# A change to a kernel

A Trainium2 kernel in raw Bass. Each change is traced through the code before it is run; then its result is given, and at the end why.

## The inputs

From the reference program:

~~~python
kernel_name = 'mk_perceiver_d1_seqx_r8_d314b1'
~~~

The reference program's inputs, by name, type and shape:

~~~text
x: float32 [16, 32, 512]
ctx_4096: float32 [16, 512, 512]
L0_xattn_x1_scale: float32 [1]
L0_xattn_x1_zp: float32 [1]
L0_xattn_x2_scale: float32 [1]
L0_xattn_x2_zp: float32 [1]
L0_attn_wq: float32 [512, 512]
L0_attn_bq: float32 [512]
L0_attn_wk: float32 [512, 512]
L0_attn_bk: float32 [512]
L0_attn_wv: float32 [512, 512]
L0_attn_bv: float32 [512]
L0_attn_wl: float32 [512, 512]
L0_attn_bl: float32 [512]
L0_ffn_A_w: float32 [512, 512]
L0_ffn_B_w: float32 [512, 512]
L0_ffn_Wq_w: float32 [16, 512]
L0_ffn_keys: float32 [64, 16]
~~~

## The kernel

This version passes the check below. Parts that the changes do not touch are left out, as marked.

~~~python
from contextlib import ExitStack
import concourse.bass as bass
from concourse import mybir
ALU = mybir.AluOpType
ACT = mybir.ActivationFunctionType
AX_X = mybir.AxisListType.X
F32 = mybir.dt.float32
BF16 = mybir.dt.bfloat16
F16 = mybir.dt.float16
U8 = mybir.dt.uint8
U32 = mybir.dt.uint32
P = 128
Q = 32
LN_EPS = 1e-5
CENTER = 128.0
NEG = -3.0e38
TOP_K = 16
S = Q // 2
CUT = 26
E_SCALE = 16384.0
SCALING = 2.0
RAW_SLOTS = 4
U8_SLOTS = 4
BF_SLOTS = 4
def view(ap, offset, dims):
    return bass.AP(ap.tensor, ap.offset + offset, [ap.ap[0]] + dims)
def build(nc, x, ctx, quant_in, biases_in, wqT, wkT, wvT, aT, bT, wrT, keysT, out):
    NB, L, D = x.shape
    TILES = NB * L // P
    BPT = P // L
    KC = D // P
    E, RD = keysT.shape[1], keysT.shape[0]
    RANK = aT.shape[1] // E
    H = 32
    HD = D // H
    LW = L + 1
    assert L == Q and H == Q and HD == 16 and ctx.shape == (NB, D, D)
    with ExitStack() as stack:
        def sb(name, shape, dt=F32):
            return stack.enter_context(nc.sbuf_tensor(name, shape, dt))
        def ps(name, shape, dt=F32):
            return stack.enter_context(nc.psum_tensor(name, shape, dt))
        def sem(name):
            return stack.enter_context(nc.semaphore(name))
# ... lines 45 to 75 left out
        sem_q1T_ready = sem("q1T_ready")
# ... lines 77 to 83 left out
        sem_x1_ready = sem("x1_ready")
# ... lines 85 to 88 left out
        sem_h2_ready = sem("h2_ready")
        sem_h2_transposed = sem("h2_transposed")
# ... lines 91 to 120 left out
        sem_ln3_mean = sem("ln3_mean")
        sem_ln3_eps = sem("ln3_eps")
        sem_ln3_rstd = sem("ln3_rstd")
        sem_ln3_shift = sem("ln3_shift")
        sem_h3_ready = sem("h3_ready")
        sem_h3_transposed = sem("h3_transposed")
        sem_h3T_ready = sem("h3T_ready")
# ... lines 128 to 130 left out
        sem_r_copied = sem("r_copied")
# ... lines 132 to 141 left out
        sem_z_gated = sem("z_gated")
        sem_zg_transposed = sem("zg_transposed")
        sem_zgT_ready = sem("zgT_ready")
        sem_out_done = sem("out_done")
        sem_y_ready = sem("y_ready")
        ctx_in = [sem(f"ctx_in{i}") for i in range(RAW_SLOTS)]
        def words(t):
            return t[:, :].bitcast(U32)
        wq, wk, wv, wa, wb = (sb(n, [P, KC, D]) for n in ("wq", "wk", "wv", "wa", "wb"))
# ... lines 151 to 153 left out
        ident = sb("ident", [P, P])
# ... lines 155 to 162 left out
        x_sb = sb("x_sb", [P, TILES, D])
# ... lines 164 to 177 left out
        h2 = sb("h2", [P, D])
# ... lines 179 to 199 left out
        h3 = sb("h3", [P, D])
        h3T = sb("h3T", [P, KC, P])
# ... lines 202 to 210 left out
        zg = sb("zg", [P, D])
        zgT = sb("zgT", [P, KC, P])
# ... lines 213 to 219 left out
        ps_t1 = ps("ps_t1", [P, 512])
        ps_t = [ps_t0, ps_t1]
        PW = 2 * BPT * LW
# ... lines 223 to 227 left out
        def centred(n):
            by_vector = sum(m <= n for m in vector_centres)
            return (sem_ctx_bf, by_vector) if n in vector_centres else (sem_ctx_bf_pool, n + 1 - by_vector)
        def product_bank(step, tile):
            return (ps_a, ps_b)[(5 * tile + step) % 2]
        block = stack.enter_context(nc.Block())
        @block.sync
        def _(sp):
            def load_ctx(n):
                if n >= RAW_SLOTS:
                    sp.wait_ge(sem_ctx_u8, n - RAW_SLOTS + 1)
                sp.dma_start(raw[:, n % RAW_SLOTS, :], ctx_dram[n]).then_inc(ctx_in[n % RAW_SLOTS], 16)
            sp.dma_start(x_sb[:, 0, :], x_dram[:, 0, :]).then_inc(sem_x_in, 16)
            for n in range(BPT):
                load_ctx(n)
            sp.dma_start(x_sb[:, 1:, :], x_dram[:, 1:, :]).then_inc(sem_x_rest_in, 16)
            sp.dma_start(wq[:, :, :], chunked(wqT)).then_inc(sem_wq_in, 16)
            sp.dma_start(biases[:, :, :], biases_in.partition_broadcast(P)).then_inc(sem_biases_in, 16)
            sp.dma_start(wk[:, :, :], chunked(wkT)).then_inc(sem_wk_in, 16)
            sp.dma_start(wv[:, :, :], chunked(wvT)).then_inc(sem_wv_in, 16)
            for n in range(BPT, BPT + 4):
                load_ctx(n)
            sp.dma_start(wr[:, :, :], chunked(wrT)).then_inc(sem_router_in, 16)
            sp.dma_start(keys[:, :], keysT).then_inc(sem_router_in, 16)
            sp.dma_start(wa[:, :, :], chunked(aT)).then_inc(sem_a_in, 16)
            sp.dma_start(wb[:, :, :], chunked(bT)).then_inc(sem_b_in, 16)
            for n in range(BPT + 4, NB):
                load_ctx(n)
            for t in range(TILES):
                sp.wait_ge(sem_y_ready, t + 1)
                sp.dma_start(out_dram[:, t, :], x_sb[:, t, :]).then_inc(sem_y_out, 16)
            sp.wait_ge(sem_y_out, 16 * TILES)
        @block.gpsimd
        def _(pool):
            nc.gpsimd.memset(ident[:, :], 0.0).then_inc(sem_identity_mask, 1)
            pool.wait_ge(sem_identity_mask, 1)
            nc.gpsimd.affine_select(out=ident[:, :], in_=ident[:, :], compare_op=ALU.not_equal, fill=1.0, base=0,
                                    pattern=[[-1, P]], channel_multiplier=1).then_inc(sem_identity, 1)
            nc.gpsimd.memset(minus_half[:, :], -0.5).then_inc(sem_identity_mask, 1)
            pool.wait_ge(sem_identity, 1)
            nc.gpsimd.tensor_copy(ident_bf[:, :], ident[:, :]).then_inc(sem_identity_bf, 1)
            pool.wait_ge(sem_identity_mask, 2)
            nc.gpsimd.memset(q1T[:, :, :, :, L:LW], 1.0).then_inc(sem_ones_q1, 1)
            def rsqrt(norm, t, mean_sem, eps_sem, rstd_sem):
                pool.wait_ge(mean_sem, t + 1)
                nc.gpsimd.tensor_scalar(var_eps[:, norm, t:t + 1], mean_var[:, norm, t, 1:2], LN_EPS, None,
                                        ALU.add).then_inc(eps_sem, 1)
                pool.wait_ge(eps_sem, t + 1)
                nc.gpsimd.tensor_tensor(rstd[:, norm, t:t + 1], var_eps[:, norm, t:t + 1], minus_half[:, :],
                                        ALU.pow).then_inc(rstd_sem, 1)
            def center_ctx(n):
                if n >= NB:
                    return
                pool.wait_ge(sem_ctx_u8, n + 1)
                if n >= BF_SLOTS:
                    pool.wait_ge(sem_stage1_done, n - BF_SLOTS + 1)
                nc.gpsimd.tensor_scalar(cbf[:, n % BF_SLOTS, :, :], cu8[:, n % U8_SLOTS, :], -CENTER, 1.0,
                                        ALU.add, ALU.mult).then_inc(sem_ctx_bf_pool, 1)
            def take_hi(t, src, hi, hi_sem, rest_sem):
                pool.wait_ge(hi_sem, t + 1)
                nc.gpsimd.tensor_tensor(src, src, hi, ALU.subtract).then_inc(rest_sem, 1)
            def make_lo(t, rest, mid, lo, rest_sem, mid_sem, lo_sem):
                pool.wait_ge(rest_sem, t + 1)
                pool.wait_ge(mid_sem, t + 1)
                nc.gpsimd.tensor_tensor(lo, rest, mid, ALU.subtract).then_inc(lo_sem, 1)
            def finish_norm_3(t):
                rsqrt(2, t, sem_ln3_mean, sem_ln3_eps, sem_ln3_rstd)
                pool.wait_ge(sem_ln3_rstd, t + 1)
                nc.gpsimd.tensor_scalar(ln3_shift[:, t:t + 1], mean_var[:, 2, t, 0:1], rstd[:, 2, t:t + 1], -1.0,
                                        ALU.mult, ALU.mult).then_inc(sem_ln3_shift, 1)
            def residual_2(t):
                pool.wait_ge(sem_o_recip, t + 1)
                pool.wait_ge(sem_v_diag, 2 * BPT * (t + 1))
                nc.gpsimd.tensor_tensor(attn[:, :].rearrange("p (h d) -> p h d", d=HD), oT[:, :, 0:HD],
                                        view(o_recip[:, :], 0, [[1, H], [0, HD]]), ALU.mult).then_inc(sem_o_scaled, 1)
                pool.wait_ge(sem_o_scaled, t + 1)
                nc.gpsimd.tensor_tensor(x_sb[:, t, :], attn[:, :], x_sb[:, t, :], ALU.add).then_inc(sem_x2_ready, 1)
            heads = lambda ap: ap.rearrange("p (h d) -> p h d", d=HD)
            rsqrt(0, 0, sem_ln1_mean, sem_ln1_eps, sem_ln1_rstd)
# ... lines 307 to 311 left out
                rsqrt(0, t, sem_ln1_mean, sem_ln1_eps, sem_ln1_rstd)
            half_heads = [[HD * H // 2, 2], [HD, H // 2], [1, HD]]
            for t in range(TILES + 1):
                if t < TILES:
                    take_hi(t, heads(q_sb[:, :]), view(q_pack[:, :], 0, [[2 * Q, H], [2, HD]]), sem_q_hi, sem_q_rest)
                if t == TILES:
                    finish_norm_3(t - 1)
                    break
                make_lo(t, heads(q_sb[:, :]), view(q_pack[:, :], Q, [[2 * Q, H], [2, HD]]),
                        view(q_pack[:, :], 1, [[2 * Q, H], [2, HD]]), sem_q_rest, sem_q_mid, sem_q_lo)
                if t >= 1:
                    finish_norm_3(t - 1)
                take_hi(t, heads(k_sb[:, :]), view(k_pack[:, :], 0, [[2 * Q, H], [2, HD]]), sem_k_hi, sem_k_rest)
                make_lo(t, view(k_sb[:, :], 0, half_heads), view(k_pack[:, :], 1, [[H * Q, 2], [2 * Q, H // 2], [2, HD]]),
                        view(k_pack_lo[:, :], 2 * HD, [[1, 2], [2 * Q, H // 2], [2, HD]]),
                        sem_k_rest, sem_k_mid, sem_k_lo)
                if t == 0:
                    center_ctx(BPT)
# ... lines 330 to 342 left out
        def _(act):
            def quantise_x(t):
                act.wait_ge(sem_ln1_done, t + 1)
                if t == 0:
                    act.wait_ge(sem_recip, 1)
                if t >= 2:
                    act.wait_ge(sem_q1_ready, t - 1)
                nc.scalar.activation(h1_u8[:, t % 2, :], h1[:, t % 2, :], ACT.Identity, bias=sc_in[:, 1:2],
                                     scale=sc_recip[:, 0:1]).then_inc(sem_x_u8, 1)
            def quantise_ctx(n):
                if n >= NB:
                    return
                act.wait_ge(ctx_in[n % RAW_SLOTS], 16 * (n // RAW_SLOTS + 1))
                if n >= U8_SLOTS:
                    act.wait_ge(*centred(n - U8_SLOTS))
                nc.scalar.activation(cu8[:, n % U8_SLOTS, :], raw[:, n % RAW_SLOTS, :], ACT.Identity,
                                     bias=sc_in[:, 3:4], scale=sc_recip[:, 2:3]).then_inc(sem_ctx_u8, 1)
            def copy_h2T(t):
                act.wait_ge(sem_h2_transposed, t + 1)
                if t >= 1:
                    act.wait_ge(sem_v_done, t)
                nc.scalar.copy(h2T[:, :, :], ps_t1[:, :]).then_inc(sem_h2T_ready, 1)
            def hi_q(t):
                act.wait_ge(sem_q_biased, t + 1)
                if t >= 1:
                    act.wait_ge(sem_qT_ready, t)
                nc.scalar.copy(view(q_pack[:, :], 0, [[2 * Q, H], [Q + 1, 2], [2, HD]]),
                               view(q_sb[:, :], 0, [[HD, H], [0, 2], [1, HD]])).then_inc(sem_q_hi, 1)
            def mid_q(t):
                act.wait_ge(sem_q_rest, t + 1)
                nc.scalar.copy(view(q_pack[:, :], Q, [[2 * Q, H], [2, HD]]),
                               view(q_sb[:, :], 0, [[HD, H], [1, HD]])).then_inc(sem_q_mid, 1)
            def hi_k(t):
                act.wait_ge(sem_k_biased, t + 1)
                if t >= 1:
                    act.wait_ge(sem_eT_ready, 2 * t)
                    act.wait_ge(sem_kT_ready, 2 * t)
                nc.scalar.copy(view(k_pack[:, :], 0, [[2 * Q, H], [Q, 2], [2, HD]]),
                               view(k_sb[:, :], 0, [[HD, H], [0, 2], [1, HD]])).then_inc(sem_k_hi, 1)
            def hi_k_again(t):
                act.wait_ge(sem_k_hi, t + 1)
                nc.scalar.copy(view(k_pack_lo[:, :], 0, [[1, 2], [2 * Q, H // 2], [2, HD]]),
                               view(k_pack[:, :], 0, [[H * Q, 2], [2 * Q, H // 2], [2, HD]])).then_inc(sem_k_hi_again, 1)
            def mid_k(t):
                act.wait_ge(sem_k_rest, t + 1)
                nc.scalar.copy(view(k_pack[:, :], 1, [[2 * Q, H], [Q, 2], [2, HD]]),
                               view(k_sb[:, :], 0, [[HD, H], [0, 2], [1, HD]])).then_inc(sem_k_mid, 1)
            def hi_v(t):
                act.wait_ge(sem_v_biased, t + 1)
                if t >= 1:
                    act.wait_ge(sem_v_diag, 2 * BPT * t)
                nc.scalar.copy(view(v_pack[:, :], 0, [[2, D]]), v_sb[:, :]).then_inc(sem_v_hi, 1)
            def mid_v(t):
                act.wait_ge(sem_v_rest, t + 1)
                nc.scalar.copy(view(v_pack[:, :], 1, [[2, D]]), v_sb[:, :]).then_inc(sem_v_mid, 1)
            def exp_scores(t, part):
                half = slice(S * part, S * (part + 1))
                act.wait_ge(sem_s_shifted, 2 * t + part + 1)
                nc.scalar.activation(probs[:, half, :], probs[:, half, :], ACT.Exp,
                                     scale=HD ** -0.5).then_inc(sem_s_exp, 1)
                act.wait_ge(sem_s_exp, 2 * t + part + 1)
                act.wait_ge(sem_kT_ready, 2 * (t + 1))
                nc.scalar.activation(e_pack.rearrange("p (i h w) -> p i h w", h=H, w=2)[:, half, :, 0],
                                     probs[:, half, :], ACT.Copy, scale=E_SCALE).then_inc(sem_e_hi, 1)
            def apply_norm_3(t):
                act.wait_ge(sem_ln3_shift, t + 1)
                if t >= 1:
                    act.wait_ge(sem_h3_transposed, t)
                nc.scalar.activation(h3[:, :], x_sb[:, t, :], ACT.Identity, bias=ln3_shift[:, t:t + 1],
                                     scale=rstd[:, 2, t:t + 1]).then_inc(sem_h3_ready, 1)
            def copy_h3T(t):
                act.wait_ge(sem_h3_transposed, t + 1)
                if t >= 1:
                    act.wait_ge(sem_z_done, t)
                nc.scalar.copy(h3T[:, :, :], ps_t1[:, :]).then_inc(sem_h3T_ready, 1)
            def copy_router_q(t):
                act.wait_ge(sem_router_q_done, t + 1)
                if t >= 1:
                    act.wait_ge(sem_router_done, t)
                nc.scalar.copy(router_qT[:, :], ps_t0[0:RD, 0:P]).then_inc(sem_router_q_ready, 1)
            def exp_gates(t):
                act.wait_ge(sem_r_masked, t + 1)
                act.wait_ge(sem_r_negmax, t + 1)
                if t >= 1:
                    act.wait_ge(sem_gate_ready, t)
                nc.scalar.activation(r_exp[:, :, :], r_scores[:, :, :], ACT.Exp,
                                     bias=r_negmax[:, 0:1]).then_inc(sem_r_exp, 1)
            def copy_zgT(t):
                act.wait_ge(sem_zg_transposed, t + 1)
                if t >= 1:
                    act.wait_ge(sem_out_done, t)
                nc.scalar.copy(zgT[:, :, :], ps_t1[:, :]).then_inc(sem_zgT_ready, 1)
            act.dma_start(sc_in[:, :], quant_in.partition_broadcast(P)).then_inc(sem_scalars_in, 16)
            quantise_x(0)
            for n in range(BPT):
                quantise_ctx(n)
            copy_h2T(0)
            for t in range(1, TILES):
                quantise_x(t)
            quantise_ctx(BPT)
            for t in range(TILES + 1):
# ... lines 444 to 446 left out
                if t < TILES:
                    hi_q(t)
                    if t == 0:
                        quantise_ctx(BPT + 1)
                    mid_q(t)
                    hi_k(t)
                if t >= 1:
                    apply_norm_3(t - 1)
                if t < TILES:
                    hi_k_again(t)
                if t >= 1:
                    copy_h3T(t - 1)
                if t < TILES:
# ... lines 460 to 463 left out
                if t == 0:
                    quantise_ctx(BPT + 3)
                else:
                    copy_router_q(t - 1)
                if t < TILES:
                    mid_v(t)
                if t >= 1:
                    exp_gates(t - 1)
                if t < TILES:
                    exp_scores(t, 0)
                if t >= 1 and t != TILES - 1:
                    copy_zgT(t - 1)
                if t < TILES:
                    exp_scores(t, 1)
                if t == TILES - 1:
                    copy_zgT(t - 1)
                if t < TILES:
                    if t == 0:
                        quantise_ctx(BPT * (t + 2))
                    quantise_ctx(BPT * (t + 2) + 1)
                    quantise_ctx(BPT * (t + 2) + 2)
                if t + 1 < TILES:
                    copy_h2T(t + 1)
        @block.vector
        def _(dve):
            def norm_stats(src, norm, t, stats_sem, mean_sem):
                nc.vector.bn_stats(stats[:, norm, t, :], src).then_inc(stats_sem, 1)
                dve.wait_ge(stats_sem, t + 1)
                nc.vector.bn_aggr(mean_var[:, norm, t, :], stats[:, norm, t, :]).then_inc(mean_sem, 1)
            def norm_apply(dst, src, norm, t, rstd_sem, done_sem):
                dve.wait_ge(rstd_sem, t + 1)
                nc.vector.tensor_scalar(dst, src, mean_var[:, norm, t, 0:1], rstd[:, norm, t:t + 1],
                                        ALU.subtract, ALU.mult).then_inc(done_sem, 1)
# ... lines 497 to 506 left out
            def center_q1(t):
                dve.wait_ge(sem_x_u8, t + 1)
                if t >= 2:
                    dve.wait_ge(sem_q1_transposed, t - 1)
                nc.vector.tensor_scalar(q1[:, t % 2, :], h1_u8[:, t % 2, :], CENTER, None, ALU.subtract, ALU.add,
                                        accum_out=q1_rowsum[:, t:t + 1]).then_inc(sem_q1_ready, 1)
            def copy_q1T(t):
                dve.wait_ge(sem_q1_transposed, t + 1)
                if t == 0:
                    dve.wait_ge(sem_ones_q1, 1)
                src = ps_t[t % 2][:, 0:D // 2].bitcast(BF16).rearrange("p (c b l) -> p c b l", c=KC, l=L)
                nc.vector.tensor_copy(q1T[:, t, :, :, 0:L], src).then_inc(sem_q1T_ready, 1)
            def center_ctx(n):
                if n >= NB:
                    return
                dve.wait_ge(sem_ctx_u8, n + 1)
                if n >= BF_SLOTS:
                    dve.wait_ge(sem_stage1_done, n - BF_SLOTS + 1)
                nc.vector.tensor_scalar(cbf[:, n % BF_SLOTS, :, :], cu8[:, n % U8_SLOTS, :], CENTER, None,
                                        ALU.subtract).then_inc(sem_ctx_bf, 1)
            def finish_product(t):
                dve.wait_ge(sem_stage1_done, BPT * (t + 1))
                ones_col = view(ps1[:, 0, :], L, [[512, 2], [LW, 2 * BPT]])
                nc.vector.tensor_scalar(colsum[:, :].rearrange("p (k g) -> p k g", k=2), ones_col, sc_off[:, 0:1],
                                        None, ALU.mult).then_inc(sem_colsum_scaled, 1)
                dve.wait_ge(sem_colsum_scaled, t + 1)
                if t >= 1:
                    dve.wait_ge(sem_y1_transposed, t)
                for k in range(2):
                    G = 2 * BPT
                    nc.vector.tensor_tensor(
                        y1T[:, 2 * k:2 * k + 2, :].rearrange("p c n -> p (c n)").rearrange("p (g l) -> p g l", l=L),
                        view(ps1[:, k, :], 0, [[LW, G], [1, L]]),
                        view(colsum[:, :], G * k, [[1, G], [0, L]]), ALU.add).then_inc(sem_y1_ready, 1)
            def residual_1(t):
                dve.wait_ge(sem_y1_transposed, t + 1)
                dve.wait_ge(sem_x_shifted, t + 1)
                nc.vector.scalar_tensor_tensor(out=x_sb[:, t, :], in0=ps_t0[:, :], scalar=sc_prod[:, 0:1],
                                               in1=x_sb[:, t, :], op0=ALU.mult, op1=ALU.add).then_inc(sem_x1_ready, 1)
                dve.wait_ge(sem_x1_ready, t + 1)
                norm_stats(x_sb[:, t, :], 1, t, sem_ln2_stats, sem_ln2_mean)
            def norm_2(t):
                if t >= 1:
                    dve.wait_ge(sem_h2_transposed, t)
                norm_apply(h2[:, :], x_sb[:, t, :], 1, t, sem_ln2_rstd, sem_h2_ready)
            def bias_q(t):
                dve.wait_ge(sem_q_done, t + 1)
                if t == 0:
                    dve.wait_ge(sem_biases_in, 16)
                if t >= 1:
                    dve.wait_ge(sem_q_lo, t)
                nc.vector.tensor_tensor(q_sb[:, :], product_bank(0, t)[:, :], biases[:, 0, :], ALU.add).then_inc(sem_q_biased, 1)
            def bias_k(t):
                dve.wait_ge(sem_k_done, t + 1)
                if t >= 1:
                    dve.wait_ge(sem_x2_ready, t)
                nc.vector.tensor_tensor(k_sb[:, :], product_bank(1, t)[:, :], biases[:, 1, :], ALU.add).then_inc(sem_k_biased, 1)
            def bias_v(t):
                dve.wait_ge(sem_v_done, t + 1)
                if t >= 1:
                    dve.wait_ge(sem_v_lo, t)
                nc.vector.tensor_tensor(v_sb[:, :], product_bank(2, t)[:, :], biases[:, 2, :], ALU.add).then_inc(sem_v_biased, 1)
            def transpose_q(t):
                dve.wait_ge(sem_q_mid, t + 1)
                dve.wait_ge(sem_q_lo, t + 1)
                if t >= 1:
                    dve.wait_ge(sem_context_done, t)
                nc.vector.transpose(words(qT).rearrange("p (i h) -> p h i", h=H),
                                    words(q_pack).rearrange("p (h r) -> p h r", r=Q)).then_inc(sem_qT_ready, 1)
            def place_q(t, quadrants):
                dve.wait_ge(sem_qT_ready, t + 1)
                if t == 0:
                    dve.wait_ge(sem_q_zeros, 1)
                if t >= 1:
                    dve.wait_ge(sem_scores_done, 2 * t)
                for j in quadrants:
                    rows = slice(Q * j, Q * j + Q)
                    nc.vector.tensor_copy(
                        words(qdiag).rearrange("p (i m) -> p i m", m=P)[rows, :, Q * j:Q * j + Q],
                        words(qT).rearrange("p (i h) -> p i h", h=H)[rows]).then_inc(sem_q_diag, 1)
            def spread_k(t):
                dve.wait_ge(sem_k_mid, t + 1)
                dve.wait_ge(sem_k_lo, t + 1)
                dve.wait_ge(sem_k_hi_again, t + 1)
                if t >= 1:
                    dve.wait_ge(sem_scores_done, 2 * t)
                nc.vector.transpose(words(kT).rearrange("p (i h) -> p h i", h=H),
                                    words(k_pack).rearrange("p (h r) -> p h r", r=Q)).then_inc(sem_kT_ready, 1)
                nc.vector.transpose(words(kT_lo).rearrange("p (i h) -> p h i", h=H // 2),
                                    words(k_pack_lo).rearrange("p (h r) -> p h r", r=Q)).then_inc(sem_kT_ready, 1)
            def transpose_v(t):
                dve.wait_ge(sem_v_mid, t + 1)
                dve.wait_ge(sem_k_lo, t + 1)
                nc.vector.transpose(vT.rearrange("p (i d) -> p d i", d=HD),
                                    words(v_pack).rearrange("p (h d) -> p d h", d=HD)).then_inc(sem_vT_ready, 1)
            def place_v(t):
                dve.wait_ge(sem_vT_ready, t + 1)
                if t == 0:
                    dve.wait_ge(sem_v_ones, BPT)
                if t >= 1:
                    dve.wait_ge(sem_context_done, t)
                for j in range(BPT):
                    rows = slice(Q * j, Q * j + Q)
                    nc.vector.tensor_copy(
                        words(vdiag).rearrange("p (i m) -> p i m", m=P)[rows, :, Q * j:Q * j + HD],
                        vT.rearrange("p (i d) -> p i d", d=HD)[rows]).then_inc(sem_v_diag, 1)
            def spread_v_lo(t):
                dve.wait_ge(sem_v_lo, t + 1)
                for j in range(BPT):
                    rows = slice(Q * j, Q * j + Q)
                    nc.vector.transpose(
                        words(vdiag_lo).rearrange("p (i m) -> p m i", m=P // 2)[rows, Q * j // 2:(Q * j + HD) // 2, :],
                        words(v_lo).rearrange("p (h d) -> p d h", d=HD // 2)[rows]).then_inc(sem_v_diag, 1)
            def softmax_shift(t, part):
                half = slice(S * part, S * (part + 1))
                dve.wait_ge(sem_scores_done, 2 * t + part + 1)
                nc.vector.tensor_reduce(s_max[:, half], ps_att[:, half, :], AX_X, ALU.max).then_inc(sem_s_max, 1)
                dve.wait_ge(sem_s_max, 2 * t + part + 1)
                nc.vector.tensor_tensor(probs[:, half, :], ps_att[:, half, :],
                                        view(s_max[:, :], S * part, [[1, S], [0, H]]),
                                        ALU.subtract).then_inc(sem_s_shifted, 1)
            def transpose_probs(t, part):
                dve.wait_ge(sem_e_hi, 2 * t + part + 1)
                values = slice(S * H * part, S * H * (part + 1))
                halves = e_pack.rearrange("p (n w) -> p n w", w=2)
                nc.vector.scalar_tensor_tensor(out=halves[:, values, 1],
                                               in0=probs[:, :, :].rearrange("p i h -> p (i h)")[:, values],
                                               scalar=E_SCALE, in1=halves[:, values, 0], op0=ALU.mult,
                                               op1=ALU.subtract).then_inc(sem_e_lo, 1)
                dve.wait_ge(sem_e_lo, 2 * t + part + 1)
                dve.wait_ge(sem_q_diag, BPT * (t + 1))
                nc.vector.transpose(words(qT)[:, values], words(k_pack)[:, values]).then_inc(sem_eT_ready, 1)
            def transpose_context(t):
                dve.wait_ge(sem_context_done, t + 1)
                nc.vector.transpose(oT[:, :, :], view(ps_att[:, 0, :], 0, [[1, H], [H, Q]])).then_inc(sem_oT_ready, 1)
                dve.wait_ge(sem_oT_ready, t + 1)
                nc.vector.reciprocal(o_recip[:, :], oT[:, :, HD]).then_inc(sem_o_recip, 1)
            def residual_2(t):
                dve.wait_ge(sem_o_recip, t + 1)
                nc.vector.tensor_tensor(attn[:, :].rearrange("p (h d) -> p h d", d=HD), oT[:, :, 0:HD],
                                        view(o_recip[:, :], 0, [[1, H], [0, HD]]), ALU.mult).then_inc(sem_o_scaled, 1)
                dve.wait_ge(sem_o_scaled, t + 1)
                nc.vector.tensor_tensor(x_sb[:, t, :], attn[:, :], x_sb[:, t, :], ALU.add).then_inc(sem_x2_ready, 1)
                dve.wait_ge(sem_x2_ready, t + 1)
            def norm_3(t):
                dve.wait_ge(sem_x2_ready, t + 1)
                norm_stats(x_sb[:, t, :], 2, t, sem_ln3_stats, sem_ln3_mean)
            def choose_experts(t):
                dve.wait_ge(sem_router_done, t + 1)
                if t >= 1:
                    dve.wait_ge(sem_r_exp, t)
                nc.vector.tensor_copy(r_scores[:, 0, :], ps_t0[:, 2 * P:2 * P + E]).then_inc(sem_r_copied, 1)
                dve.wait_ge(sem_r_copied, t + 1)
                nc.vector.max(r_top[:, 0, :], r_scores[:, 0, :]).then_inc(sem_r_top8, 1)
                dve.wait_ge(sem_r_top8, t + 1)
                nc.vector.match_replace(r_rest[:, :], r_top[:, 0, :], r_scores[:, 0, :], NEG).then_inc(sem_r_first8, 1)
                nc.vector.tensor_scalar(r_negmax[:, :], r_top[:, 0, 0:1], -1.0, None, ALU.mult).then_inc(sem_r_negmax, 1)
                dve.wait_ge(sem_r_first8, t + 1)
                nc.vector.max(r_top[:, 1, :], r_rest[:, :]).then_inc(sem_r_next8, 1)
                dve.wait_ge(sem_r_next8, t + 1)
                nc.vector.match_replace(r_scores[:, 1, :], r_top[:, 1, :], r_rest[:, :], NEG).then_inc(sem_r_masked, 1)
            def gates(t):
                dve.wait_ge(sem_r_exp, t + 1)
                nc.vector.tensor_tensor(gate[:, :], r_exp[:, 0, :], r_exp[:, 1, :], ALU.subtract)\
                    .then_inc(sem_gate_ready, 1)
                dve.wait_ge(sem_gate_ready, t + 1)
                nc.vector.tensor_reduce(gate_sum[:, :], gate[:, :], AX_X, ALU.add).then_inc(sem_gate_sum, 1)
                dve.wait_ge(sem_gate_sum, t + 1)
                nc.vector.reciprocal(gate_recip[:, :], gate_sum[:, :]).then_inc(sem_gate_recip, 1)
            def gate_z(t):
                dve.wait_ge(sem_z_done, t + 1)
                if t >= 1:
                    dve.wait_ge(sem_zg_transposed, t)
                nc.vector.scalar_tensor_tensor(
                    out=zg[:, :].rearrange("p (e r) -> p e r", e=E),
                    in0=product_bank(3, t + 1)[:, :].rearrange("p (e r) -> p e r", e=E), scalar=SCALING, in1=view(gate[:, :], 0, [[1, E], [0, RANK]]), op0=ALU.mult,
                    op1=ALU.mult).then_inc(sem_z_gated, 1)
            def residual_3(t):
                dve.wait_ge(sem_out_done, t + 1)
                dve.wait_ge(sem_gate_recip, t + 1)
                nc.vector.scalar_tensor_tensor(out=x_sb[:, t, :], in0=product_bank(4, t + 1)[:, :], scalar=gate_recip[:, 0:1],
                                               in1=x_sb[:, t, :], op0=ALU.mult, op1=ALU.add).then_inc(sem_y_ready, 1)
            def norm_1(t):
                if t >= 2:
                    dve.wait_ge(sem_x_u8, t - 1)
                norm_apply(h1[:, t % 2, :], x_sb[:, t, :], 0, t, sem_ln1_rstd, sem_ln1_done)
            def shift_x(t):
                dve.wait_ge(sem_q1_ready, t + 1)
                if t == 0:
                    dve.wait_ge(sem_consts, 4)
                nc.vector.tensor_scalar(row_term[:, t:t + 1], q1_rowsum[:, t:t + 1], sc_base[:, 0:1], sc_row[:, 0:1],
                                        ALU.add, ALU.mult).then_inc(sem_row_scale, 1)
                dve.wait_ge(sem_row_scale, t + 1)
                nc.vector.tensor_scalar(x_sb[:, t, :], x_sb[:, t, :], row_term[:, t:t + 1], None,
                                        ALU.add).then_inc(sem_x_shifted, 1)
# ... lines 702 to 727 left out
            for t in range(TILES + 1):
# ... lines 729 to 739 left out
                        copy_q1T(3)
                    transpose_q(t)
                    place_q(t, (0, 1))
                    bias_v(t)
                    place_q(t, (2, 3))
                    spread_k(t)
                if t >= 1:
                    choose_experts(t - 1)
                if t < TILES:
                    transpose_v(t)
                if 1 <= t and t != TILES - 1:
                    gates(t - 1)
                    gate_z(t - 1)
                if t == 0:
                    center_ctx(BPT + 2)
                    for u in range(1, TILES):
                        shift_x(u)
                if t < TILES:
                    softmax_shift(t, 0)
                    place_v(t)
                    softmax_shift(t, 1)
                if t + 1 < TILES:
                    finish_product(t + 1)
                if t < TILES:
                    spread_v_lo(t)
                    transpose_probs(t, 0)
                if t + 1 < TILES:
                    residual_1(t + 1)
                if t < TILES:
                    transpose_probs(t, 1)
                if t + 1 < TILES:
                    norm_2(t + 1)
                if t == TILES - 1:
                    gates(t - 1)
                    gate_z(t - 1)
                elif t >= 1:
                    residual_3(t - 1)
                if t < TILES:
                    transpose_context(t)
                if t == TILES - 1:
                    residual_2(t)
                    norm_stats(x_sb[:, t, :], 2, t, sem_ln3_stats, sem_ln3_mean)
                    residual_3(t - 1)
        @block.tensor
        def _(pe):
            def transpose_q1(t):
                pe.wait_ge(sem_q1_ready, t + 1)
                if t == 0:
                    pe.wait_ge(sem_identity_bf, 1)
                if t == 1:
                    pe.wait_ge(sem_h2T_ready, 1)
                if t == 2:
                    pe.wait_ge(sem_x1_ready, 1)
                if t == 3:
                    pe.wait_ge(sem_q1T_ready, 2)
                dst = ps_t[t % 2][:, 0:D // 2].bitcast(BF16)
                for c in range(KC):
                    last = nc.tensor.transpose(dst[:, c * P:(c + 1) * P], q1[:, t % 2, c::KC], ident_bf[:, :])
                last.then_inc(sem_q1_transposed, 1)
            def product(t):
                pe.wait_ge(sem_q1T_ready, t + 1)
                if t >= 1:
                    pe.wait_ge(sem_y1_ready, 2 * t)
                for b in range(BPT):
                    n = BPT * t + b
                    pe.wait_ge(*centred(n))
                    for m in range(KC):
                        col = (m % 2) * BPT * LW + b * LW
                        for c in range(KC):
                            last = nc.tensor.matmul(ps1[:, m // 2, col:col + LW],
                                                    cbf[:, n % BF_SLOTS, c, m * P:(m + 1) * P],
                                                    q1T[:, t, c, b, :], start=(c == 0), stop=(c == KC - 1))
                    last.then_inc(sem_stage1_done, 1)
            def transpose_y1(t):
                pe.wait_ge(sem_y1_ready, 2 * (t + 1))
                if t == 0:
                    pe.wait_ge(sem_identity, 1)
                    pe.wait_ge(sem_q1T_ready, 1)
                if t == 1:
                    pe.wait_ge(sem_q1T_ready, TILES)
                if t >= 2:
                    pe.wait_ge(sem_r_copied, t - 1)
                for c in range(KC):
                    last = nc.tensor.transpose(ps_t0[:, c * P:(c + 1) * P], y1T[:, c, :], ident[:, :])
                last.then_inc(sem_y1_transposed, 1)
            def transpose_rows(src, ready, done, t):
                pe.wait_ge(ready, t + 1)
                for c in range(KC):
                    last = nc.tensor.transpose(ps_t1[:, c * P:(c + 1) * P], src[:, c * P:(c + 1) * P], ident[:, :])
                last.then_inc(done, 1)
            def project(dst, aT, w, done, chunks=range(KC)):
                for c in chunks:
                    last = nc.tensor.matmul(dst[:, :], aT[:, c, :], w[:, c, :], start=(c == 0), stop=(c == KC - 1))
                if c == KC - 1:
                    last.then_inc(done, 1)
            def qkv(t):
                pe.wait_ge(sem_h2T_ready, t + 1)
                if t == 0:
                    pe.wait_ge(sem_wq_in, 16)
                if t >= 2:
                    pe.wait_ge(sem_z_gated, t - 1)
                project(product_bank(0, t), h2T, wq, sem_q_done)
                if t == 0:
                    transpose_q1(1)
                    transpose_q1(2)
                if t == 0:
                    pe.wait_ge(sem_wk_in, 16)
                if t >= 2:
                    pe.wait_ge(sem_y_ready, t - 1)
                project(product_bank(1, t), h2T, wk, sem_k_done)
                if t == 0:
                    transpose_q1(3)
                if t == 0:
                    pe.wait_ge(sem_wv_in, 16)
                pe.wait_ge(sem_q_biased, t + 1)
                project(product_bank(2, t), h2T, wv, sem_v_done, range(0, KC - 1))
                if t >= 1:
                    transpose_rows(h3, sem_h3_ready, sem_h3_transposed, t - 1)
                project(product_bank(2, t), h2T, wv, sem_v_done, range(KC - 1, KC))
            def router_q(t):
                pe.wait_ge(sem_h3T_ready, t + 1)
                if t == 0:
                    pe.wait_ge(sem_router_in, 32)
                pe.wait_ge(sem_x1_ready, min(t + 2, TILES))
                if t >= 1:
                    pe.wait_ge(sem_r_copied, t)
                for c in range(KC):
                    last = nc.tensor.matmul(ps_t0[0:RD, 0:P], wr[:, c, :], h3T[:, c, :], start=(c == 0),
                                            stop=(c == KC - 1))
                last.then_inc(sem_router_q_done, 1)
            def router_scores(t):
                pe.wait_ge(sem_router_q_ready, t + 1)
                nc.tensor.matmul(ps_t0[:, 2 * P:2 * P + E], router_qT[:, :], keys[:, :], start=True,
                                 stop=True).then_inc(sem_router_done, 1)
            def scores(t):
                pe.wait_ge(sem_q_diag, BPT * (t + 1))
# ... lines 876 to 878 left out
                for i in range(Q):
# ... lines 880 to 886 left out
                    if (i + 1) % S == 0:
                        last.then_inc(sem_scores_done, 1)
            def context(t, first, end):
                if first == 0:
                    pe.wait_ge(sem_v_diag, 2 * BPT * (t + 1))
                e_halves = eT.rearrange("p (i h w) -> p i h w", h=H, w=2)
                for i in range(first, end):
                    if i % S == 0:
                        pe.wait_ge(sem_eT_ready, 2 * t + i // S + 1)
                    e_hi, e_lo = e_halves[:, i, :, 0], e_halves[:, i, :, 1]
                    v_hi = view(vdiag[:, :], 2 * P * i, [[2, P]])
                    v_mid = view(vdiag[:, :], 2 * P * i + 1, [[2, P]])
                    nc.tensor.matmul(ps_att[:, i, :], v_hi, e_hi, start=True, stop=False)
                    nc.tensor.matmul(ps_att[:, i, :], v_hi, e_lo, start=False, stop=False)
                    nc.tensor.matmul(ps_att[:, i, :], v_mid, e_hi, start=False, stop=False)
                    nc.tensor.matmul(ps_att[:, i, :], v_mid, e_lo, start=False, stop=False)
                    last = nc.tensor.matmul(ps_att[:, i, :], vdiag_lo[:, P * i:P * (i + 1)], e_hi, start=False,
                                            stop=True)
                if end == Q:
                    last.then_inc(sem_context_done, 1)
            def bottleneck(t):
                router_q(t)
                if t == 0:
                    pe.wait_ge(sem_a_in, 16)
                if t + 1 < TILES:
                    pe.wait_ge(sem_k_biased, t + 2)
                else:
                    pe.wait_ge(sem_y_ready, t)
                project(product_bank(3, t + 1), h3T, wa, sem_z_done, range(0, 1))
                router_scores(t)
                project(product_bank(3, t + 1), h3T, wa, sem_z_done, range(1, KC))
            def output(t):
                pe.wait_ge(sem_zgT_ready, t + 1)
                if t == 0:
                    pe.wait_ge(sem_b_in, 16)
                if t + 1 < TILES:
                    pe.wait_ge(sem_v_biased, t + 2)
                project(product_bank(4, t + 1), zgT, wb, sem_out_done)
            transpose_q1(0)
            product(0)
            transpose_y1(0)
            transpose_rows(h2, sem_h2_ready, sem_h2_transposed, 0)
            for t in range(TILES + 1):
                if t < TILES:
                    qkv(t)
                else:
                    pe.wait_ge(sem_zgT_ready, t - 1)
                    transpose_rows(h3, sem_h3_ready, sem_h3_transposed, t - 1)
                if t >= 1:
                    bottleneck(t - 1)
                if t < TILES:
                    scores(t)
                if t + 1 < TILES:
                    product(t + 1)
                if t >= 1 and t != TILES - 1:
                    pe.wait_ge(sem_h3T_ready, t)
                    transpose_rows(zg, sem_z_gated, sem_zg_transposed, t - 1)
                    output(t - 1)
                if t + 1 < TILES:
                    transpose_y1(t + 1)
                if t < TILES:
                    context(t, 0, CUT)
                if t + 1 < TILES:
                    if t >= 1:
                        pe.wait_ge(sem_zgT_ready, t)
                    else:
                        pe.wait_ge(sem_q1T_ready, TILES)
                    transpose_rows(h2, sem_h2_ready, sem_h2_transposed, t + 1)
                elif t < TILES:
                    pe.wait_ge(sem_h3T_ready, t)
                    transpose_rows(zg, sem_z_gated, sem_zg_transposed, t - 1)
                if t < TILES:
                    context(t, CUT, Q)
                if t == TILES - 1:
                    output(t - 1)
_PLAIN = ["x", "ctx_4096"]
_QUANT = ["L0_xattn_x1_scale", "L0_xattn_x1_zp", "L0_xattn_x2_scale", "L0_xattn_x2_zp"]
_BIASES = ["L0_attn_bq", "L0_attn_bk", "L0_attn_bv"]
_TRANSPOSED = ["L0_attn_wq", "L0_attn_wk", "L0_attn_wv", "L0_ffn_A_w", "L0_ffn_B_w", "L0_ffn_Wq_w", "L0_ffn_keys"]
def kernel(**inputs):
# ... lines 967 to 976 left out
    for name, a in laid:
        a = _np.ascontiguousarray(a)
        arrays[f"in_{name}_dram"] = a
        args.append(nc.dram_tensor(f"in_{name}_dram", a.shape, _mybir.dt.from_np(a.dtype), kind="ExternalInput").ap())
    out = nc.dram_tensor("out_0_dram", inputs["x"].shape, _mybir.dt.float32, kind="ExternalOutput").ap()
# ... lines 982 to 985 left out
~~~

## The check

Each version is built for the chip and then run in the instruction-level simulator with its race detector on. The run must end, and the outputs must be finite and agree with the reference within bounds. A version can fail by a data race, a semaphore race, a deadlock, NaN or inf, wrong values, a read of memory that it has not written, or a refusal by the build. The simulator fills memory that was never written with NaN and refuses most reads of bytes that still belong to an earlier tile.

## Change 1, to the kernel above

~~~diff
--- before.py
+++ after.py
@@ -315,12 +315,12 @@
                 if t < TILES:
                     take_hi(t, heads(q_sb[:, :]), view(q_pack[:, :], 0, [[2 * Q, H], [2, HD]]), sem_q_hi, sem_q_rest)
                 if t == TILES:
+                    rsqrt(2, t - 1, sem_ln3_mean, sem_ln3_eps, sem_ln3_rstd)
+                    break
+                if t >= 1:
                     finish_norm_3(t - 1)
-                    break
                 make_lo(t, heads(q_sb[:, :]), view(q_pack[:, :], Q, [[2 * Q, H], [2, HD]]),
                         view(q_pack[:, :], 1, [[2 * Q, H], [2, HD]]), sem_q_rest, sem_q_mid, sem_q_lo)
-                if t >= 1:
-                    finish_norm_3(t - 1)
                 take_hi(t, heads(k_sb[:, :]), view(k_pack[:, :], 0, [[2 * Q, H], [2, HD]]), sem_k_hi, sem_k_rest)
                 make_lo(t, view(k_sb[:, :], 0, half_heads), view(k_pack[:, :], 1, [[H * Q, 2], [2 * Q, H // 2], [2, HD]]),
                         view(k_pack_lo[:, :], 2 * HD, [[1, 2], [2 * Q, H // 2], [2, HD]]),
@@ -407,14 +407,18 @@
             def apply_norm_3(t):
                 act.wait_ge(sem_ln3_shift, t + 1)
                 if t >= 1:
-                    act.wait_ge(sem_h3_transposed, t)
+                    act.wait_ge(sem_h3_transposed, 2 * t)
                 nc.scalar.activation(h3[:, :], x_sb[:, t, :], ACT.Identity, bias=ln3_shift[:, t:t + 1],
                                      scale=rstd[:, 2, t:t + 1]).then_inc(sem_h3_ready, 1)
+            def copy_half(dst, half):
+                return nc.scalar.copy(dst[:, KC // 2 * half:KC // 2 * (half + 1), :],
+                                      ps_t1[:, D // 2 * half:D // 2 * (half + 1)])
             def copy_h3T(t):
-                act.wait_ge(sem_h3_transposed, t + 1)
                 if t >= 1:
                     act.wait_ge(sem_z_done, t)
-                nc.scalar.copy(h3T[:, :, :], ps_t1[:, :]).then_inc(sem_h3T_ready, 1)
+                for half in range(2):
+                    act.wait_ge(sem_h3_transposed, 2 * t + half + 1)
+                    copy_half(h3T, half).then_inc(sem_h3T_ready, 1)
             def copy_router_q(t):
                 act.wait_ge(sem_router_q_done, t + 1)
                 if t >= 1:
@@ -428,10 +432,11 @@
                 nc.scalar.activation(r_exp[:, :, :], r_scores[:, :, :], ACT.Exp,
                                      bias=r_negmax[:, 0:1]).then_inc(sem_r_exp, 1)
             def copy_zgT(t):
-                act.wait_ge(sem_zg_transposed, t + 1)
                 if t >= 1:
                     act.wait_ge(sem_out_done, t)
-                nc.scalar.copy(zgT[:, :, :], ps_t1[:, :]).then_inc(sem_zgT_ready, 1)
+                for half in range(2):
+                    act.wait_ge(sem_zg_transposed, 2 * t + half + 1)
+                    copy_half(zgT, half).then_inc(sem_zgT_ready, 1)
             act.dma_start(sc_in[:, :], quant_in.partition_broadcast(P)).then_inc(sem_scalars_in, 16)
             quantise_x(0)
             for n in range(BPT):
@@ -450,7 +455,7 @@
                         quantise_ctx(BPT + 1)
                     mid_q(t)
                     hi_k(t)
-                if t >= 1:
+                if 1 <= t < TILES:
                     apply_norm_3(t - 1)
                 if t < TILES:
                     hi_k_again(t)
@@ -467,7 +472,7 @@
                     copy_router_q(t - 1)
                 if t < TILES:
                     mid_v(t)
-                if t >= 1:
+                if t >= 1 and t != TILES - 1:
                     exp_gates(t - 1)
                 if t < TILES:
                     exp_scores(t, 0)
@@ -476,6 +481,7 @@
                 if t < TILES:
                     exp_scores(t, 1)
                 if t == TILES - 1:
+                    exp_gates(t - 1)
                     copy_zgT(t - 1)
                 if t < TILES:
                     if t == 0:
@@ -676,7 +682,7 @@
             def gate_z(t):
                 dve.wait_ge(sem_z_done, t + 1)
                 if t >= 1:
-                    dve.wait_ge(sem_zg_transposed, t)
+                    dve.wait_ge(sem_zg_transposed, 2 * t)
                 nc.vector.scalar_tensor_tensor(
                     out=zg[:, :].rearrange("p (e r) -> p e r", e=E),
                     in0=product_bank(3, t + 1)[:, :].rearrange("p (e r) -> p e r", e=E), scalar=SCALING, in1=view(gate[:, :], 0, [[1, E], [0, RANK]]), op0=ALU.mult,
@@ -743,21 +749,21 @@
                     bias_v(t)
                     place_q(t, (2, 3))
                     spread_k(t)
-                if t >= 1:
+                if 1 <= t and t != TILES - 1:
                     choose_experts(t - 1)
+                if t == 0:
+                    center_ctx(BPT + 2)
                 if t < TILES:
                     transpose_v(t)
                 if 1 <= t and t != TILES - 1:
                     gates(t - 1)
                     gate_z(t - 1)
-                if t == 0:
-                    center_ctx(BPT + 2)
-                    for u in range(1, TILES):
-                        shift_x(u)
                 if t < TILES:
                     softmax_shift(t, 0)
                     place_v(t)
                     softmax_shift(t, 1)
+                if t == 0:
+                    shift_x(1)
                 if t + 1 < TILES:
                     finish_product(t + 1)
                 if t < TILES:
@@ -769,7 +775,11 @@
                     transpose_probs(t, 1)
                 if t + 1 < TILES:
                     norm_2(t + 1)
+                if t == 0:
+                    for u in range(2, TILES):
+                        shift_x(u)
                 if t == TILES - 1:
+                    choose_experts(t - 1)
                     gates(t - 1)
                     gate_z(t - 1)
                 elif t >= 1:
@@ -780,6 +790,8 @@
                     residual_2(t)
                     norm_stats(x_sb[:, t, :], 2, t, sem_ln3_stats, sem_ln3_mean)
                     residual_3(t - 1)
+                    dve.wait_ge(sem_h3_transposed, 2 * t)
+                    norm_apply(h3[:, :], x_sb[:, t, :], 2, t, sem_ln3_rstd, sem_h3_ready)
         @block.tensor
         def _(pe):
             def transpose_q1(t):
@@ -822,10 +834,12 @@
                 for c in range(KC):
                     last = nc.tensor.transpose(ps_t0[:, c * P:(c + 1) * P], y1T[:, c, :], ident[:, :])
                 last.then_inc(sem_y1_transposed, 1)
-            def transpose_rows(src, ready, done, t):
+            def transpose_rows(src, ready, done, t, halves=True):
                 pe.wait_ge(ready, t + 1)
                 for c in range(KC):
                     last = nc.tensor.transpose(ps_t1[:, c * P:(c + 1) * P], src[:, c * P:(c + 1) * P], ident[:, :])
+                    if halves and c == KC // 2 - 1:
+                        last.then_inc(done, 1)
                 last.then_inc(done, 1)
             def project(dst, aT, w, done, chunks=range(KC)):
                 for c in chunks:
@@ -857,13 +871,14 @@
                     transpose_rows(h3, sem_h3_ready, sem_h3_transposed, t - 1)
                 project(product_bank(2, t), h2T, wv, sem_v_done, range(KC - 1, KC))
             def router_q(t):
-                pe.wait_ge(sem_h3T_ready, t + 1)
                 if t == 0:
                     pe.wait_ge(sem_router_in, 32)
                 pe.wait_ge(sem_x1_ready, min(t + 2, TILES))
                 if t >= 1:
                     pe.wait_ge(sem_r_copied, t)
                 for c in range(KC):
+                    if c % (KC // 2) == 0:
+                        pe.wait_ge(sem_h3T_ready, 2 * t + 2 * c // KC + 1)
                     last = nc.tensor.matmul(ps_t0[0:RD, 0:P], wr[:, c, :], h3T[:, c, :], start=(c == 0),
                                             stop=(c == KC - 1))
                 last.then_inc(sem_router_q_done, 1)
@@ -916,21 +931,23 @@
                 router_scores(t)
                 project(product_bank(3, t + 1), h3T, wa, sem_z_done, range(1, KC))
             def output(t):
-                pe.wait_ge(sem_zgT_ready, t + 1)
+                pe.wait_ge(sem_zgT_ready, 2 * t + 1)
                 if t == 0:
                     pe.wait_ge(sem_b_in, 16)
                 if t + 1 < TILES:
                     pe.wait_ge(sem_v_biased, t + 2)
-                project(product_bank(4, t + 1), zgT, wb, sem_out_done)
+                project(product_bank(4, t + 1), zgT, wb, sem_out_done, range(0, KC // 2))
+                pe.wait_ge(sem_zgT_ready, 2 * t + 2)
+                project(product_bank(4, t + 1), zgT, wb, sem_out_done, range(KC // 2, KC))
             transpose_q1(0)
             product(0)
             transpose_y1(0)
-            transpose_rows(h2, sem_h2_ready, sem_h2_transposed, 0)
+            transpose_rows(h2, sem_h2_ready, sem_h2_transposed, 0, halves=False)
             for t in range(TILES + 1):
                 if t < TILES:
                     qkv(t)
                 else:
-                    pe.wait_ge(sem_zgT_ready, t - 1)
+                    pe.wait_ge(sem_zgT_ready, 2 * (t - 1))
                     transpose_rows(h3, sem_h3_ready, sem_h3_transposed, t - 1)
                 if t >= 1:
                     bottleneck(t - 1)
@@ -939,7 +956,7 @@
                 if t + 1 < TILES:
                     product(t + 1)
                 if t >= 1 and t != TILES - 1:
-                    pe.wait_ge(sem_h3T_ready, t)
+                    pe.wait_ge(sem_h3T_ready, 2 * t)
                     transpose_rows(zg, sem_z_gated, sem_zg_transposed, t - 1)
                     output(t - 1)
                 if t + 1 < TILES:
@@ -948,12 +965,12 @@
                     context(t, 0, CUT)
                 if t + 1 < TILES:
                     if t >= 1:
-                        pe.wait_ge(sem_zgT_ready, t)
+                        pe.wait_ge(sem_zgT_ready, 2 * t)
                     else:
                         pe.wait_ge(sem_q1T_ready, TILES)
-                    transpose_rows(h2, sem_h2_ready, sem_h2_transposed, t + 1)
+                    transpose_rows(h2, sem_h2_ready, sem_h2_transposed, t + 1, halves=False)
                 elif t < TILES:
-                    pe.wait_ge(sem_h3T_ready, t)
+                    pe.wait_ge(sem_h3T_ready, 2 * t)
                     transpose_rows(zg, sem_z_gated, sem_zg_transposed, t - 1)
                 if t < TILES:
                     context(t, CUT, Q)
~~~

### Trace

1. Hunks in diff order, with D=512 (H=32, HD=16), KC=4, L=32, BPT=4; TILES reads as 4 from `copy_q1T(3)` and `transpose_q1(3)`.
   - Pool loop: `finish_norm_3(t-1)` moves ahead of `make_lo` for q; the last trip runs only `rsqrt(2, t-1, ...)`.
   - ACT: `apply_norm_3` waits `2 * t`; new `copy_half`; `copy_h3T` and `copy_zgT` copy `ps_t1` in two halves, two increments each.
   - ACT loop: `apply_norm_3` is skipped at t=TILES; `exp_gates(2)` moves after `exp_scores(3,1)`.
   - DVE: the `gate_z` wait is doubled; `choose_experts(2)`, `center_ctx(6)` and the `shift_x` calls move; `norm_apply` into `h3` is added for tile 3.
   - PE: `transpose_rows` gains a mid increment; `router_q` and `output` wait by halves; the `ps_t1` guards are doubled; h2 uses `halves=False`.

2. Pool move: can `finish_norm_3(t-1)` before `make_lo` make a cycle? It waits `sem_ln3_mean` t, from DVE `norm_3(t-1)`. For tiles 0..2 that call is in unprinted lines 729-739, and it must be there since no later printed line of the loop calls `norm_3`. Those lines precede `transpose_q(t)`, the DVE instruction that waits `sem_q_lo` t+1. `norm_3` needs `sem_x2_ready` t, from the preceding tile's residual. On the printed lines nothing before `norm_3` needs q_lo of tile t: `bias_q(t)` waits q_lo only to t. No cycle shows.

3. Tile 3 normalisation: who supplies `h3`, and is its semaphore sound? DVE at t=3 runs `residual_2(3)`, which ends with a wait on x2_ready, then `norm_stats`, `residual_3(2)`, `wait_ge(sem_h3_transposed, 6)` and `norm_apply(h3...)`, which waits ln3_rstd 4. Pool's last trip issues `rsqrt(2,3)` after `sem_ln3_mean` 4, so rstd[:,2,3] exists and mean_var is complete through that chain. `sem_h3_ready` reaches 3 by ACT and 4 by DVE; the DVE increment follows transposed 6, which follows PE's wait for 3. The increments are ordered, and the old readers of `h3` have finished. `ln3_shift` for tile 3 is no longer read, because ACT skips that call.

4. Does `choose_experts(2)` placed late at t=3 deadlock? It follows `transpose_probs(3,1)`, which needs e_hi 8 from `exp_scores(3,1)`. ACT issues that before the moved `exp_gates(2)`, and `exp_gates(2)` waits r_masked 3 from `choose_experts(2)`. `gates(2)` then gets r_exp 3. `gate_z(2)` waits z_done 3 from PE's `bottleneck(2)`, ahead of scores(3). PE transposes zg(2) after `context(3,0,26)`, which needs eT_ready 8, already given. Only then does DVE wait for context_done 4. The chain runs forward.

5. Is `ps_t0` kept until that later read? After `router_scores(2)`, the next write there is `router_q(3)`, which waits `sem_r_copied` 3. `transpose_y1(3)` was in trip 2. The late read is covered.

6. `shift_x` and `center_ctx`: `residual_1(1)` waits x_shifted 2, and `shift_x(1)` now precedes it on DVE; lines 702-727 are partly unprinted, and no printed loop line issues `shift_x(0)`. `shift_x(2)` and `(3)` come before trip 1's `residual_1(2)`. `center_ctx(6)` needs ctx_u8 7 and stage1_done 3. The first comes from ACT ahead of `quantise_ctx(7)` in call order (index 6 is unprinted, lines 460-463), and `product(0)` gives the second. Neither depends on `transpose_v(0)` in the printed lines.

7. Counts. In `router_q`, c=0 waits 2t+1+0 and c=2 waits 2t+4//4+1 = 2t+2. `output` waits 2t+1, then 2t+2. `copy_h3T` for tile 0 waits 1 then 2, for tile 1 waits 3 then 4, for tile 3 waits 7 then 8. `gate_z(1)` waits zg_transposed 2. Trip 4's guard waits zgT_ready 6, that is three tiles of two. h2 keeps one increment per tile, matching `copy_h2T`'s t+1. `project` split into ranges (0,2) and (2,4) starts at c=0, stops at c=3, and increments only when c==3. All agree.

8. New concurrency on `ps_t1`. Its declaration is `ps("ps_t1", [P, 512])` in F32: 512 × 4 = 2048 bytes per partition, exactly one PSUM bank in size. PE runs `nc.tensor.transpose(ps_t1[:, c * P:(c + 1) * P], ...)` for c=0..3, and after c=1 increments `done`. Nothing between c=1 and c=2 makes PE wait. On that increment, ACT meets `act.wait_ge(sem_h3_transposed, 2 * t + half + 1)` with half=0 and issues `copy_half`, reading columns 0..255, bytes 0..1023. PE at that time writes columns 256..511, bytes 1024..2047.

9. Is the disjoint column range enough? The Trainium skill's PSUM page says that two different engines touching one bank in the same 32-partition quadrant collide, even at disjoint columns, and that the chip does not arbitrate; colliding reads return wrong data. The read and the write both span all 128 partitions, so every quadrant is shared. Could a bank boundary fall between the halves? A boundary there would need an unaligned 2 KiB tensor, and then c=0..1 and c=2..3 would lie in separate banks; a tensor of exactly one bank's size gives no ground for that.

10. Could another semaphore order the two? ACT's read of half 0 waits only on the mid increment and, for later tiles, an old z_done. PE's c=2 transpose waits for nothing that ACT produces after that. Neither direction is ordered. The earlier code waited for the single increment after c=3, so ACT began after all four transposes.

11. The same pair appears for zg: the mid increment of `sem_zg_transposed` releases `copy_half(zgT, 0)` while c=2 and 3 write the bank. Elsewhere the kernel splits PSUM by bank: softmax's half is S·H·4 = 16·32·4 = 2048 bytes, so DVE reads one half while scores fill the other bank. The new halves of 1024 bytes do not have that separation.

12. Weighing: the reordering, counts and the tile 3 normalisation hold on the printed lines, with no cycle and no ambiguous increment. The unordered ACT read against PE write inside `ps_t1` is present for every tile, first at h3 of tile 0, on every schedule as far as ordering goes. The bytes are disjoint, so values in a simulator could still be right; the remaining doubt is only whether the check works by bank, and it names bank conflicts. The forecast is a PSUM bank conflict reported as a data race.

Verdict before the run: it fails with a data race (chance of passing: 14 in 100).

### Result

The version failed with a data race.

~~~text
PsumBankConflict: PSUM bank conflict (core 0): Activation READ(ps_t1) and the earlier PE WRITE(ps_t1) both use PSUM bank 7, partitions 0-31, and nothing orders them: the earlier instruction is PE instruction #443 and engine Activation is only synchronized with PE instructions through #441.
Prior Instruction I-1521 :  PE Matmult out=[dt.float32@ps_t1_set+384:[[512, 128], [1, 128]]] in=[dt.float32@ident_set:[[128, 128], [1, 128]], dt.float32@h3_set+384:[[512, 128], [1, 128]]] start_tensor_calc=True stop_tensor_calc=True is_transpose=True tile_size=(128, 128) tile_position=(0, 0)  update:S[h3_transposed]++1
Current Instruction I-370 : ACT TensorCopy wait:S[h3_transposed]>=1 out=[dt.float32@h3T_set:[[512, 128], [1, 256]]] in=[dt.float32@ps_t1_set:[[512, 128], [1, 256]]]  update:S[h3T_ready]++1
~~~

## Trying a fix

Step 8 found it: PE #443 (I-1521) writes `ps_t1` from column 384, while ACT I-370 reads columns 0..255 after `h3_transposed>=1`, synchronized only through #441. Step 11 finds the zg twin. Releasing either copy must follow all four transposes; half copies can stay.

~~~diff
--- before.py
+++ after.py
@@ -408,5 +408,5 @@
                 act.wait_ge(sem_ln3_shift, t + 1)
                 if t >= 1:
-                    act.wait_ge(sem_h3_transposed, 2 * t)
+                    act.wait_ge(sem_h3_transposed, t)
                 nc.scalar.activation(h3[:, :], x_sb[:, t, :], ACT.Identity, bias=ln3_shift[:, t:t + 1],
                                      scale=rstd[:, 2, t:t + 1]).then_inc(sem_h3_ready, 1)
@@ -418,5 +418,5 @@
                     act.wait_ge(sem_z_done, t)
                 for half in range(2):
-                    act.wait_ge(sem_h3_transposed, 2 * t + half + 1)
+                    act.wait_ge(sem_h3_transposed, t + 1)
                     copy_half(h3T, half).then_inc(sem_h3T_ready, 1)
             def copy_router_q(t):
@@ -436,5 +436,5 @@
                     act.wait_ge(sem_out_done, t)
                 for half in range(2):
-                    act.wait_ge(sem_zg_transposed, 2 * t + half + 1)
+                    act.wait_ge(sem_zg_transposed, t + 1)
                     copy_half(zgT, half).then_inc(sem_zgT_ready, 1)
             act.dma_start(sc_in[:, :], quant_in.partition_broadcast(P)).then_inc(sem_scalars_in, 16)
@@ -683,5 +683,5 @@
                 dve.wait_ge(sem_z_done, t + 1)
                 if t >= 1:
-                    dve.wait_ge(sem_zg_transposed, 2 * t)
+                    dve.wait_ge(sem_zg_transposed, t)
                 nc.vector.scalar_tensor_tensor(
                     out=zg[:, :].rearrange("p (e r) -> p e r", e=E),
@@ -791,5 +791,5 @@
                     norm_stats(x_sb[:, t, :], 2, t, sem_ln3_stats, sem_ln3_mean)
                     residual_3(t - 1)
-                    dve.wait_ge(sem_h3_transposed, 2 * t)
+                    dve.wait_ge(sem_h3_transposed, t)
                     norm_apply(h3[:, :], x_sb[:, t, :], 2, t, sem_ln3_rstd, sem_h3_ready)
         @block.tensor
@@ -835,10 +835,8 @@
                     last = nc.tensor.transpose(ps_t0[:, c * P:(c + 1) * P], y1T[:, c, :], ident[:, :])
                 last.then_inc(sem_y1_transposed, 1)
-            def transpose_rows(src, ready, done, t, halves=True):
+            def transpose_rows(src, ready, done, t):
                 pe.wait_ge(ready, t + 1)
                 for c in range(KC):
                     last = nc.tensor.transpose(ps_t1[:, c * P:(c + 1) * P], src[:, c * P:(c + 1) * P], ident[:, :])
-                    if halves and c == KC // 2 - 1:
-                        last.then_inc(done, 1)
                 last.then_inc(done, 1)
             def project(dst, aT, w, done, chunks=range(KC)):
@@ -943,5 +941,5 @@
             product(0)
             transpose_y1(0)
-            transpose_rows(h2, sem_h2_ready, sem_h2_transposed, 0, halves=False)
+            transpose_rows(h2, sem_h2_ready, sem_h2_transposed, 0)
             for t in range(TILES + 1):
                 if t < TILES:
@@ -969,5 +967,5 @@
                     else:
                         pe.wait_ge(sem_q1T_ready, TILES)
-                    transpose_rows(h2, sem_h2_ready, sem_h2_transposed, t + 1, halves=False)
+                    transpose_rows(h2, sem_h2_ready, sem_h2_transposed, t + 1)
                 elif t < TILES:
                     pe.wait_ge(sem_h3T_ready, 2 * t)
~~~

Both half copies now start after the tile's last transpose, and PE's next write to `ps_t1` waits for both through `sem_h3T_ready` or `sem_zgT_ready`. Meanwhile `router_q` writes `ps_t0`, and `output` writes `ps_a` or `ps_b`. The new risk is a missed count: all printed waits on the two transposed semaphores now go by one per tile. A fault among the moved calls near left-out lines could have been hidden, but the printed chains run forward, so passing is likely. Chance of passing: 88 in 100.

The patched version passed the check.

The run confirms that the patch cures the fault; it was not run on a chip. It gives up the overlap of the first half's copy with the last two transposes, but keeps the half copies and the consumers' half waits. "Releasing either copy must follow all four transposes" is stricter than the rule: putting the halves in separate banks, or holding the third transpose back until the first half's copy is done, would also do. The zg edits were not tested alone. Each loop's second wait on the transposed count is now redundant.

## Why change 1 failed

The deciding rule is in the check's message and in the Trainium skill's PSUM page alike: order is needed per bank and partitions, and disjoint columns do not help. Before the change, the single increment after c=3 held ACT's copy back until PE had finished with the bank. A chip would be harmed when the two overlap: the page gives PE write against ScalarE read in one bank and quadrant as `PSUM_COLLISION`, with wrong data read.

The trace in hindsight. The forecast was right. Steps 8 to 10 decided it and hold. One clause of step 12 is false: the check as printed lists a data race and does not name bank conflicts. Step 9's doubt about a bank boundary inside `ps_t1` is settled by the message, and so is step 12's doubt: the check works by bank and partitions. Steps 2 and 6 lean on left-out lines for the calls of `norm_3`, `shift_x(0)` and `quantise_ctx(6)`; step 11's `ps_att` comparison leans on the partly left-out score loop and an unprinted declaration. Step 11's zg pair is the same fault again, and the patched version orders it in the same way as h3. That version also passed with the moved calls and the tile 3 normalisation in place.

To carry over. When a semaphore increment is moved earlier so that another engine may read half of a PSUM tile, check whether the producing engine still writes the same bank and quadrants with nothing to order that write against the read; disjoint columns do not make that safe.
